# A change to a kernel

A Trainium2 kernel in raw Bass. Each change is traced through the code before it is run; then its result is given, and at the end why.

## The inputs

The reference program's inputs, by name, type and shape:

~~~text
x: float32 [2, 64, 1024]
ctx_4096: float32 [2, 1024, 1024]
L0_xattn_x1_scale: float32 [1]
L0_xattn_x1_zp: float32 [1]
L0_xattn_x2_scale: float32 [1]
L0_xattn_x2_zp: float32 [1]
L0_attn_Wq: float32 [1024, 1024]
L0_attn_Wk: float32 [256, 1024]
L0_attn_Wv: float32 [256, 1024]
L0_attn_Wo: float32 [1024, 1024]
L0_ffn_qweight: int8 [1024, 1024]
L0_ffn_scales: float32 [1024]
L0_ffn_bias: float32 [1024]
L0_ffn_lora_A: float32 [16, 1024]
L0_ffn_lora_B: float32 [1024, 16]
~~~

## The kernel

This version passes the check below.

~~~python
import struct
from contextlib import ExitStack
import concourse.bass as bass
from concourse import mybir
P = 128
B, T, E = 2, 64, 1024
KT = E // P
HALF = 512
HKV, DH = 8, 32
A, R = 2, 4
G = 4
LORA_R = 16
LORA_SCALE = 2.0
EPS = 1e-5
HIGH_BYTE = 0x64
HALF_BASE = 1024.0
HALF_FILL = struct.unpack("<f", bytes([0, HIGH_BYTE, 0, HIGH_BYTE]))[0]
WIDEN = [(0, slice(0, 4)), (0, slice(4, 8)), (1, slice(0, 4)), (1, slice(4, 8))]
FILLS = [(0, 4), (4, 4), (8, 4), (12, 4)]
UNITS = B * KT
WARM_A, WARM_B, WARM_0, WARM_1 = 9, 3, 2, 4
F32 = mybir.dt.float32
F32R = mybir.dt.float32r
BF16 = mybir.dt.bfloat16
F16 = mybir.dt.float16
U8 = mybir.dt.uint8
I8 = mybir.dt.int8
ALU = mybir.AluOpType
ACT = mybir.ActivationFunctionType
AX = mybir.AxisListType
PIECES = [(0, 2), (2, 2), (4, 4)]
OUT_PIECES = [(0, HALF // 2), (HALF // 2, HALF), (HALF + HALF // 2, HALF // 2)]
A_COLS = 2 * LORA_R
WO_PIECES = [(0, 2 * P), (2 * P, 4 * P), (6 * P, 2 * P)]
WO_PAD = 16
def unit(b, k):
    return k * B + b
C_ID, C_COS, C_SIN, C_MASK = 0, P, P + DH, P + 2 * DH
C_ALL = P + 2 * DH + T
S1, S2, Z1, Z2 = range(4)
def build(nc, x, ctx_in, params, consts, wk_in, wv_in, wq_in, wo_in, qwT, aT, bT, bias, scales, out):
    with ExitStack() as es:
        def sb(name, shape, dt):
            return es.enter_context(nc.sbuf_tensor(name, shape, dt))
        def sem(name):
            return es.enter_context(nc.semaphore(name))
        def at(name, address, shape, dt):
            return nc.alloc_sbuf_tensor_at(name, shape, dt, offset=address)
        banks = es.enter_context(nc.psum_tensor("bank", [P, 8 * HALF], F32))
        bank = [banks[:, i * HALF:(i + 1) * HALF] for i in range(8)]
        raw = sb("raw", [P, UNITS * E], F32)
        raw_at = nc.sbuf_base - 4 * UNITS * E
        turned = sb("turned", [P, 4 * E], F32)
        turned_at = nc.sbuf_base - 16 * E
        ctxq = sb("ctxq", [P, UNITS * E], F16)
        ctx_bytes = ctxq[:, :].bitcast(U8).rearrange("p (n two) -> p n two", two=2)
        wq = sb("wq", [P, 2, KT, HALF], F32)
        wq_at = nc.sbuf_base - 4 * KT * E
        wk = sb("wk", [P, KT, R * A * DH], F32)
        wv = sb("wv", [P, KT, R * A * DH], F32)
        cst = sb("cst", [P, C_ALL], F32)
        par = sb("par", [P, 4], F32)
        sc = sb("sc", [P, 9], F32)
        z_u8 = sb("z_u8", [P, 1], U8)
        xs = sb("xs", [P, E], F32)
        x0r = sb("x0r", [P, E], F32)
        x1 = sb("x1", [P, E], F32)
        x1c = sb("x1c", [P, E], F32)
        nrm = sb("nrm", [P, E], F32)
        nT = sb("nT", [P, KT, P], F32)
        y_u8 = sb("y_u8", [P, E], U8)
        warmb = sb("warmb", [P, HALF], BF16)
        q1 = sb("q1", [P, E], BF16)
        q1T = sb("q1T", [P, KT, P], BF16)
        shift_parts = sb("shift_parts", [P, 2, T], F16)
        identb = sb("identb", [P, P], BF16)
        maskb = sb("maskb", [P, G, T], BF16)
        stats = sb("stats", [P, 2, 6], F32)
        mv = sb("mv", [P, 2], F32)
        psum = sb("psum", [P, 3, 3], F32)
        mean = sb("mean", [P, 3], F32)
        sqsum = sb("sqsum", [P, 3], F32)
        rs = sb("rs", [P, 3, 5], F32)
        rot_tab = sb("rot_tab", [P, 2 * DH], F32)
        rowsum = sb("rowsum", [P, 2], F32)
        warm = sb("warm", [P, 1], F32)
        kr = sb("kr", [P, A * R * DH], F32)
        v2 = sb("v2", [P, B, A * R * DH], F32)
        kT = sb("kT", [P, A, P], F32)
        rmax = sb("rmax", [P, A, R, G], F32)
        rsum = sb("rsum", [P, A, R, G], F32)
        rinv = sb("rinv", [P, A, R, G], F32)
        ripS = x0r[:, :].rearrange("p (a i t) -> p a i t", a=A, i=G)
        rinvX = sb("rinvX", [P, A, HALF], F32)
        lora = sb("lora", [P, P], F32R)
        bTs = sb("bTs", [P, E], F32)
        aTs = sb("aTs", [P, KT, LORA_R], F32)
        wo_row = raw[:, 0:KT * (WO_PAD + E)].rearrange("p (k n) -> p k n", k=KT)
        wo, wo_sum = wo_row[:, :, WO_PAD:], wo_row[:, :, WO_PAD - 1]
        late_at = KT * (WO_PAD + E)
        late = raw[:, late_at:UNITS * E]
        qw_words = late[:, 0:2 * E].bitcast(mybir.dt.int32).rearrange("p (k n) -> p k n", k=KT)
        qw8 = late[:, 0:2 * E].bitcast(I8).rearrange("p (k n) -> p k n", k=KT)
        qwa = at("qwa", wq_at, [P, KT, A_COLS + E], F32R)
        aF, qwf = qwa[:, :, 0:A_COLS], qwa[:, :, A_COLS:A_COLS + E]
        n_hi, n_lo = (at(name, raw_at + 4 * (late_at + (2 + j) * E), [P, KT, P], F32R)
                      for j, name in enumerate(("n_hi", "n_lo")))
        dn4 = late[:, 4 * E:4 * E + P]
        bF = at("bF", turned_at + 12 * E, [P, E], F32R)
        scl = late[:, 5 * E:6 * E]
        bia = late[:, 6 * E:7 * E]
        unused = [q1[:, :], q1T[:, :, :].rearrange("p k t -> p (k t)")]
        att = ctxq[:, :].bitcast(F32)
        sS = att[:, 0:2048].rearrange("p (a r i t) -> p a r i t", a=A, r=R, i=G)
        eS = att[:, 2048:4096].rearrange("p (a r i t) -> p a r i t", a=A, r=R, i=G)
        pT = att[:, 4096:6144].rearrange("p (a r m t) -> p a r m t", a=A, r=R, m=2)
        qr = att[:, 6144:7168]
        rot = att[:, 7168:8192]
        qT = turned[:, 0:E].rearrange("p (k t) -> p k t", k=KT)
        cT = turned[:, E:2 * E].rearrange("p (k t) -> p k t", k=KT)
        base = turned[:, 2 * E:3 * E]
        outs = att[:, 0:E]
        sq_out = rot
        ident = cst[:, C_ID:C_ID + P]
        cos, sin = rot_tab[:, 0:DH], rot_tab[:, DH:2 * DH]
        XT = [None, [bank[0], bank[6], bank[1]], [bank[2], bank[3], bank[4]]]
        XP = [bank[2], bank[3]]
        QP, KP, VP = bank[7], bank[5], bank[6]
        KTP, QTP = bank[0], [bank[1], bank[7]]
        SCO = [bank[2], bank[3], bank[4], bank[5]]
        score_pairs = [banks[:, (2 + 2 * j) * HALF:(4 + 2 * j) * HALF].rearrange("p (r n) -> p r n", r=2)
                       for j in range(2)]
        PTP = [bank[2], bank[4]]
        CTP, RIP = [[bank[0], bank[1]], [bank[3], bank[5]]], [bank[6], bank[7]]
        WOP = [bank[0], bank[1], bank[6]]
        FFP = [bank[5], bank[7], bank[1]]
        LDP = bank[0]
        LUP = [bank[6], bank[2]]
        s_par, s_cst, s_x = sem("par_loaded"), sem("ident_loaded"), sem("x_loaded")
        s_tabs = sem("rotary_and_mask_loaded")
        s_ctx = [sem(f"ctx{c}_loaded") for c in range(KT + 1)]
        s_wq = [sem(f"wq{c}_loaded") for c in range(4)]
        s_wk, s_wv = sem("wk_loaded"), sem("wv_loaded")
        s_wo = [sem(f"wo{c}_loaded") for c in range(4)]
        s_qw, s_scl, s_bia = sem("qw_loaded"), sem("scales_loaded"), sem("bias_loaded")
        s_aT, s_bT = sem("aT_loaded"), sem("bT_loaded")
        s_out = sem("out_stored")
        s_warm = sem("warm_ready")
        s_wb = sem("keep_warm_operand_ready")
        s_sc = sem("scalars_step")
        s_cb = sem("bf16_ident_ready")
        s_mb = sem("bf16_mask_ready")
        s_parts = sem("zero_point_rest_split")
        s_bn = sem("bn_stats_done")
        s_mv = sem("mean_var_ready")
        s_var = sem("variance_ready")
        s_sd = sem("deviation_ready")
        s_nw = sem("newton_step")
        s_n0 = sem("x_normed")
        s_y = sem("q1_rounded")
        s_q1 = sem("q1_ready")
        s_row = sem("rowconst_ready")
        s_x0r = sem("x0r_ready")
        s_q1t = sem("q1_transposed")
        s_q1T = sem("q1T_ready")
        s_u8 = sem("ctx_rounded")
        s_u8a = sem("last_ctx_rounded_by_scalar")
        s_fill = [sem(f"high_bytes{c}_filled") for c in range(len(FILLS))]
        s_xp = sem("cross_product_done")
        s_x1 = sem("x1_ready")
        s_mean = sem("mean_ready")
        s_psum = sem("first_sums_added")
        s_cen = sem("centred")
        s_cena = sem("last_piece_centred")
        s_nt = sem("norm_transposed")
        s_nTa = sem("nT_first_half_ready")
        s_nTb = sem("nT_second_half_ready")
        s_sq = sem("squares_summed")
        s_tab = sem("rotation_tables_ready")
        s_q = sem("q_done")
        s_k = sem("k_done")
        s_v = sem("v_done")
        s_v2 = sem("v2_ready")
        s_rp = sem("rotation_products")
        s_rk = sem("rotated")
        s_qt = sem("q_transposed")
        s_qT = sem("qT_ready")
        s_kt = sem("k_transposed")
        s_kT = sem("kT_ready")
        s_s = sem("scores_done")
        s_max = sem("rowmax_ready")
        s_sub = sem("scores_shifted")
        s_exp = sem("exp_ready")
        s_pt = sem("exp_transposed")
        s_pT = sem("pT_ready")
        s_c = sem("attention_done")
        s_sum = sem("rowsum_ready")
        s_inv = sem("rinv_ready")
        s_rX = sem("rinvX_ready")
        s_rt = sem("rinv_transposed")
        s_rip = sem("rinv_transposed_copied")
        s_cT = sem("cT_ready")
        s_o = sem("wo_done")
        s_ws, s_wsv = sem("wo_rows_summed"), sem("first_wo_rows_summed")
        s_x1c = sem("x1_less_mean_ready")
        s_x2 = sem("x2_centred")
        s_x2b = sem("x2_plus_bias")
        s_qwf = sem("qwf_ready")
        s_aF, s_bh, s_bF = sem("aF_parts_ready"), sem("lora_B_high_ready"), sem("bF_parts_ready")
        s_hi, s_lo = sem("n_hi_ready"), sem("n_lo_ready")
        s_dn, s_ldT = sem("lora_down_spread"), sem("lora_down_transposed")
        s_lh, s_lora, s_lu = sem("lora_high_ready"), sem("lora_ready"), sem("lora_up_done")
        s_xl, s_ff, s_t, s_fin = sem("x2_plus_lora"), sem("ffn_done"), sem("scaled_ready"), sem("final_ready")
        block = es.enter_context(nc.Block())
        def halves():
            return [(h, slice(h * HALF, (h + 1) * HALF)) for h in range(2)]
        def ffn_out(j):
            at0 = A_COLS if j == 0 else 0
            return FFP[j][:, at0:at0 + OUT_PIECES[j][1]]
        def wide(piece):
            h, ks = piece
            cols = slice(h * HALF, (h + 1) * HALF)
            return qwf[:, ks, cols], qw8[:, ks, cols]
        def fill(engine, c):
            u0, n = FILLS[c]
            words = ctxq[:, u0 * E:(u0 + n) * E].bitcast(F32)
            engine.memset(words, HALF_FILL).then_inc(s_fill[c], 1)
        @block.sync
        def _(sp):
            sp.dma_start(xs[:, :], x).then_inc(s_x, 16)
            raw_v = raw[:, :].rearrange("p (k b n) -> p k b n", k=KT, b=B)
            for k in range(KT - 1):
                sp.dma_start(raw_v[:, k], ctx_in[k]).then_inc(s_ctx[k], 16)
            for h, cols in halves():
                sp.dma_start(raw_v[:, KT - 1, :, cols], ctx_in[KT - 1][:, :, cols]).then_inc(s_ctx[KT - 1 + h], 16)
            sp.dma_start(cst[:, P:C_ALL], consts[:, P:C_ALL]).then_inc(s_tabs, 16)
            sp.dma_start(wk[:, :, :], wk_in).then_inc(s_wk, 16)
            for c in range(4):
                h, kk = divmod(c, 2)
                ks = slice(4 * kk, 4 * kk + 4)
                sp.dma_start(wq[:, h, ks, :], wq_in[c]).then_inc(s_wq[c], 16)
                if c == 1:
                    sp.dma_start(wv[:, :, :], wv_in).then_inc(s_wv, 16)
            sp.wait_ge(s_u8, UNITS)
            sp.wait_ge(s_u8a, 2)
            for c in range(4):
                sp.dma_start(wo[:, 2 * c:2 * c + 2, :], wo_in[c]).then_inc(s_wo[c], 16)
                if c == 1:
                    sp.dma_start(aTs[:, :, :], aT.rearrange("p (k n) -> p k n", k=KT)).then_inc(s_aT, 16)
                    for j in range(P // LORA_R):
                        sp.dma_start(bTs[j * LORA_R:(j + 1) * LORA_R, :], bT).then_inc(s_bT, 16)
            sp.dma_start(qw_words, qwT.rearrange("(k p) n -> p k n", p=P)).then_inc(s_qw, 16)
            sp.dma_start(bia, bias.partition_broadcast(P)).then_inc(s_bia, 16)
            sp.dma_start(scl, scales.partition_broadcast(P)).then_inc(s_scl, 16)
            for j, (at0, n) in enumerate(OUT_PIECES):
                sp.wait_ge(s_fin, j + 1)
                sp.dma_start(out[:, at0:at0 + n], outs[:, at0:at0 + n]).then_inc(s_out, 16)
            sp.wait_ge(s_out, 16 * len(OUT_PIECES))
        @block.scalar
        def _(act):
            act.dma_start(par[:, :], params).then_inc(s_par, 16)
            act.dma_start(ident, consts[:, C_ID:C_ID + P]).then_inc(s_cst, 16)
            def deviation(i):
                act.wait_ge(s_var, i + 1)
                nc.scalar.activation(rs[:, i, 1:2], rs[:, i, 0:1], ACT.Sqrt).then_inc(s_sd, 1)
            def squares(i):
                if i == 1:
                    act.wait_ge(s_cen, 2)
                    act.wait_ge(s_cena, 1)
                else:
                    act.wait_ge(s_x2, len(WO_PIECES))
                nc.scalar.activation(sq_out, nrm[:, :], ACT.Square, accum_out=sqsum[:, i:i + 1]).then_inc(s_sq, 1)
            def centre_last(i, src):
                act.wait_ge(s_mean, i)
                nc.scalar.activation(nrm[:, HALF:E], src[:, HALF:E], ACT.Identity,
                                     bias=mean[:, i:i + 1]).then_inc(s_cena, 1)
            act.wait_ge(s_warm, 1)
            nc.scalar.activation(warm[:, :], warm[:, :], ACT.Sqrt).then_inc(s_warm, 1)
            deviation(0)
            act.wait_ge(s_y, 1)
            nc.scalar.activation(q1[:, :], y_u8[:, :], ACT.Identity, bias=sc[:, 3:4],
                                 accum_out=rowsum[:, 0:1]).then_inc(s_q1, 1)
            act.wait_ge(s_q1t, 1)
            nc.scalar.activation(q1T[:, :, :], XT[1][0][:, :].bitcast(BF16), ACT.Copy).then_inc(s_q1T, 1)
            act.wait_ge(s_fill[3], 1)
            u = unit(1, KT - 1)
            for h, cols in halves():
                act.wait_ge(s_ctx[KT - 1 + h], 16)
                nc.scalar.activation(ctx_bytes[:, u * E:(u + 1) * E, 0][:, cols], raw[:, u * E:(u + 1) * E][:, cols],
                                     ACT.Identity, scale=sc[:, 1:2], bias=par[:, Z2:Z2 + 1]).then_inc(s_u8a, 1)
            act.wait_ge(s_tabs, 16)
            nc.scalar.activation(maskb[:, :, :], cst[:, C_MASK:C_MASK + T].unsqueeze(1).to_broadcast([P, G, T]),
                                 ACT.Copy).then_inc(s_mb, 1)
            centre_last(1, x1)
            for j, (k, n) in enumerate(PIECES[0:2]):
                act.wait_ge(s_nt, j + 1)
                nc.scalar.activation(nT[:, k:k + n, :], XT[1][j][:, 0:n * P], ACT.Copy).then_inc(s_nTa, 1)
            squares(1)
            deviation(1)
            nc.scalar.activation(warm[:, :], warm[:, :], ACT.Exp).then_inc(s_warm, 1)
            act.wait_ge(s_kt, 1)
            nc.scalar.activation(kT[:, :, :], KTP[:, 0:2 * P], ACT.Copy).then_inc(s_kT, 1)
            def take_queries(a):
                act.wait_ge(s_qt, a + 1)
                nc.scalar.activation(qT[:, 4 * a:4 * a + 4, :], QTP[a][:, :], ACT.Copy).then_inc(s_qT, 1)
            def exponent(a, j):
                act.wait_ge(s_sub, 2 * a + j + 1)
                nc.scalar.activation(eS[:, a, 2 * j:2 * j + 2], sS[:, a, 2 * j:2 * j + 2], ACT.Exp,
                                     scale=float(DH) ** -0.5).then_inc(s_exp, 1)
            def take_pT(a, j):
                act.wait_ge(s_pt, 2 * a + j + 1)
                nc.scalar.activation(pT[:, a, 2 * j:2 * j + 2], PTP[j][:, :], ACT.Copy).then_inc(s_pT, 1)
            def take_inverse(a):
                act.wait_ge(s_rt, a + 1)
                nc.scalar.activation(ripS[:, a], RIP[a][:, :], ACT.Copy).then_inc(s_rip, 1)
            def sum_wo(k):
                act.wait_ge(s_wo[k // 2], 16)
                if k >= 4:
                    act.wait_ge(s_ws, k - 3)
                nc.scalar.activation(unused[k % 2], wo[:, k, :], ACT.Copy,
                                     accum_out=wo_sum[:, k:k + 1]).then_inc(s_ws, 1)
            take_queries(0)
            act.wait_ge(s_v, 1)
            act.wait_ge(s_nw, 8)
            for b in range(B):
                toks = slice(b * T, (b + 1) * T)
                for x in range(2):
                    nc.scalar.activation(v2[x * T:(x + 1) * T, b, :], VP[toks, 0:2 * P], ACT.Copy,
                                         scale=rs[toks, 1, 4:5]).then_inc(s_v2, 1)
            sum_wo(2)
            exponent(0, 0)
            exponent(0, 1)
            take_pT(0, 0)
            take_pT(0, 1)
            take_inverse(0)
            for k in (3, 4, 5):
                sum_wo(k)
            take_queries(1)
            for k in (6, 7):
                sum_wo(k)
            exponent(1, 0)
            exponent(1, 1)
            take_pT(1, 0)
            take_pT(1, 1)
            take_inverse(1)
            nc.scalar.activation(warm[:, :], warm[:, :], ACT.Sqrt).then_inc(s_warm, 1)
            act.wait_ge(s_qw, 16)
            nc.scalar.activation(*wide(WIDEN[3]), ACT.Copy).then_inc(s_qwf, 1)
            for j, (at0, n) in enumerate(WO_PIECES):
                act.wait_ge(s_nt, len(PIECES) + j + 1)
                nc.scalar.activation(n_hi[:, at0 // P:(at0 + n) // P, :], XT[2][j][:, 0:n], ACT.Copy).then_inc(s_hi, 1)
            squares(2)
            act.wait_ge(s_ff, 1)
            nc.scalar.activation(dn4.rearrange("p (c n) -> p c n", c=4),
                                 FFP[0][:, 0:A_COLS].unsqueeze(1).to_broadcast([P, 4, A_COLS]),
                                 ACT.Copy).then_inc(s_dn, 1)
            deviation(2)
            act.wait_ge(s_ldT, 1)
            nc.scalar.activation(lora[:, :], LDP[:, 0:P], ACT.Copy, scale=LORA_SCALE).then_inc(s_lh, 1)
        @block.gpsimd
        def _(pool):
            nc.gpsimd.memset(warmb[:, :], 1.0).then_inc(s_wb, 1)
            for c in (1, 2, 3):
                fill(nc.gpsimd, c)
            pool.wait_ge(s_row, 1)
            nc.gpsimd.tensor_scalar(x0r[:, :], xs[:, :], rowsum[:, 1:2], 0.0, ALU.add, ALU.add).then_inc(s_x0r, 1)
            pool.wait_ge(s_bT, 16 * (P // LORA_R))
            nc.gpsimd.tensor_copy(bF[:, :], bTs[:, :]).then_inc(s_bh, 1)
            pool.wait_ge(s_bh, 1)
            for q in (1, 3):
                rows = slice(q * P // 4, (q + 1) * P // 4)
                nc.gpsimd.tensor_tensor(bF[rows, :], bTs[rows, :], bF[rows, :], ALU.subtract).then_inc(s_bF, 1)
            pool.wait_ge(s_bF, 2)
            pool.wait_ge(s_rk, 3)
            pool.wait_ge(s_aT, 16)
            nc.gpsimd.tensor_copy(aF[:, :, 0:LORA_R], aTs[:, :, :]).then_inc(s_aF, 1)
            pool.wait_ge(s_aF, 1)
            nc.gpsimd.tensor_tensor(aF[:, :, LORA_R:A_COLS], aTs[:, :, :], aF[:, :, 0:LORA_R],
                                    ALU.subtract).then_inc(s_aF, 1)
            pool.wait_ge(s_qw, 16)
            for piece in WIDEN[:3]:
                nc.gpsimd.tensor_copy(*wide(piece)).then_inc(s_qwf, 1)
        @block.vector
        def _(dve):
            nc.vector.memset(warm[:, :], 1.0).then_inc(s_warm, 1)
            fill(nc.vector, 0)
            def newton(i):
                dve.wait_ge(s_sd, i + 1)
                nc.vector.reciprocal(rs[:, i, 2:3], rs[:, i, 1:2]).then_inc(s_nw, 1)
                dve.wait_ge(s_nw, 4 * i + 1)
                nc.vector.scalar_tensor_tensor(out=rs[:, i, 3:4], in0=rs[:, i, 2:3], scalar=rs[:, i, 0:1],
                                               in1=rs[:, i, 2:3], op0=ALU.mult, op1=ALU.mult).then_inc(s_nw, 1)
                dve.wait_ge(s_nw, 4 * i + 2)
                nc.vector.tensor_scalar(rs[:, i, 3:4], rs[:, i, 3:4], -0.5, 1.5, ALU.mult, ALU.add).then_inc(s_nw, 1)
                dve.wait_ge(s_nw, 4 * i + 3)
                nc.vector.tensor_tensor(rs[:, i, 4:5], rs[:, i, 3:4], rs[:, i, 2:3], ALU.mult).then_inc(s_nw, 1)
                dve.wait_ge(s_nw, 4 * i + 4)
            def centre(i, src, pieces):
                total = psum[:, i, 0:1]
                dve.wait_ge(s_x1, pieces)
                nc.vector.tensor_scalar(mean[:, i:i + 1], total, psum[:, i, pieces - 1:pieces], -1.0 / E,
                                        ALU.add, ALU.mult).then_inc(s_mean, 1)
                dve.wait_ge(s_mean, i)
                for k, n in PIECES[0:2]:
                    nc.vector.tensor_scalar(nrm[:, k * P:(k + n) * P], src[:, k * P:(k + n) * P], mean[:, i:i + 1],
                                            None, ALU.add).then_inc(s_cen, 1)
            def x2_centred(j):
                at0, n = WO_PIECES[j]
                cols = slice(at0, at0 + n)
                skip = 1 if j == 0 else 0
                dve.wait_ge(s_o, j + 1)
                nc.vector.tensor_tensor(nrm[:, cols], WOP[j][:, skip:skip + n], x1c[:, cols], ALU.add).then_inc(s_x2, 1)
            def split_low(j):
                k, n = WO_PIECES[j][0] // P, WO_PIECES[j][1] // P
                dve.wait_ge(s_hi, j + 1)
                nc.vector.tensor_tensor(n_lo[:, k:k + n, :], XT[2][j][:, 0:n * P].rearrange("p (k t) -> p k t", k=n),
                                        n_hi[:, k:k + n, :], ALU.subtract).then_inc(s_lo, 1)
            def variance(i):
                dve.wait_ge(s_sq, i)
                nc.vector.tensor_scalar(rs[:, i, 0:1], sqsum[:, i:i + 1], 1.0 / E, EPS,
                                        ALU.mult, ALU.add).then_inc(s_var, 1)
            dve.wait_ge(s_x, 16)
            for h, cols in halves():
                nc.vector.bn_stats(stats[:, h, :], xs[:, cols]).then_inc(s_bn, 1)
            dve.wait_ge(s_bn, 2)
            nc.vector.bn_aggr(mv[:, :], stats[:, :, :].rearrange("p a b -> p (a b)")).then_inc(s_mv, 1)
            dve.wait_ge(s_mv, 1)
            nc.vector.tensor_scalar(rs[:, 0, 0:1], mv[:, 1:2], EPS, None, ALU.add).then_inc(s_var, 1)
            dve.wait_ge(s_par, 16)
            nc.vector.reciprocal(sc[:, 0:2], par[:, S1:S2 + 1])
            nc.vector.tensor_copy(z_u8[:, :], par[:, Z1:Z1 + 1])
            nc.vector.tensor_tensor(sc[:, 2:3], par[:, S1:S1 + 1], par[:, S2:S2 + 1], ALU.mult)
            nc.vector.tensor_scalar(sc[:, 4:5], par[:, Z2:Z2 + 1], HALF_BASE, None, ALU.add).then_inc(s_sc, 1)
            dve.wait_ge(s_sc, 1)
            nc.vector.tensor_scalar(sc[:, 3:4], z_u8[:, :], -1.0, None, ALU.mult)
            nc.vector.tensor_scalar(sc[:, 6:7], sc[:, 4:5], sc[:, 2:3], -1.0, ALU.mult, ALU.mult).then_inc(s_sc, 1)
            dve.wait_ge(s_sc, 2)
            nc.vector.tensor_tensor(sc[:, 8:9], par[:, Z1:Z1 + 1], sc[:, 3:4], ALU.add).then_inc(s_sc, 1)
            dve.wait_ge(s_sc, 3)
            nc.vector.tensor_scalar(sc[:, 5:6], sc[:, 8:9], -1.0, None, ALU.mult)
            nc.vector.tensor_scalar(sc[:, 7:8], sc[:, 6:7], sc[:, 8:9], -float(E), ALU.mult, ALU.mult).then_inc(s_sc, 1)
            newton(0)
            nc.vector.tensor_scalar(nrm[:, :], xs[:, :], mv[:, 0:1], rs[:, 0, 4:5],
                                    ALU.subtract, ALU.mult).then_inc(s_n0, 1)
            dve.wait_ge(s_sc, 4)
            dve.wait_ge(s_n0, 1)
            nc.vector.tensor_scalar(y_u8[:, :], nrm[:, :], sc[:, 0:1], par[:, Z1:Z1 + 1],
                                    ALU.mult, ALU.add).then_inc(s_y, 1)
            dve.wait_ge(s_cst, 16)
            nc.vector.tensor_copy(identb[:, :], ident).then_inc(s_cb, 1)
            def quantise(u, cols):
                src = raw[:, u * E:(u + 1) * E]
                to = ctx_bytes[:, u * E:(u + 1) * E, 0]
                nc.vector.tensor_scalar(to[:, cols], src[:, cols], sc[:, 1:2], par[:, Z2:Z2 + 1],
                                        ALU.mult, ALU.add).then_inc(s_u8, 1)
            rest = sc[:, 5:6].to_broadcast([P, T])
            nc.vector.tensor_copy(shift_parts[:, 0, :], rest).then_inc(s_parts, 1)
            dve.wait_ge(s_parts, 1)
            nc.vector.tensor_tensor(shift_parts[:, 1, :], rest, shift_parts[:, 0, :], ALU.subtract).then_inc(s_parts, 1)
            for k in range(KT - 1):
                dve.wait_ge(s_ctx[k], 16)
                if k == 1:
                    dve.wait_ge(s_q1, 1)
                    nc.vector.tensor_scalar(rowsum[:, 1:2], rowsum[:, 0:1], sc[:, 6:7], sc[:, 7:8],
                                            ALU.mult, ALU.add).then_inc(s_row, 1)
                if k % 2 == 0:
                    dve.wait_ge(s_fill[k // 2], 1)
                for b in range(B):
                    quantise(unit(b, k), slice(0, E))
            for h, cols in halves():
                dve.wait_ge(s_ctx[KT - 1 + h], 16)
                quantise(unit(0, KT - 1), cols)
            dve.wait_ge(s_x0r, 1)
            for h, cols in halves():
                dve.wait_ge(s_xp, h + 1)
                nc.vector.scalar_tensor_tensor(out=x1[:, cols], in0=XP[h][:, :], scalar=sc[:, 2:3],
                                               in1=x0r[:, cols], op0=ALU.mult, op1=ALU.add,
                                               accum_out=psum[:, 1, h:h + 1]).then_inc(s_x1, 1)
            centre(1, x1, 2)
            dve.wait_ge(s_nt, 3)
            nc.vector.tensor_copy(nT[:, 4:8, :], XT[1][2][:, :].rearrange("p (k t) -> p k t", k=4)).then_inc(s_nTb, 1)
            variance(1)
            newton(1)
            dve.wait_ge(s_tabs, 16)
            nc.vector.tensor_scalar(rot_tab[:, :], cst[:, C_COS:C_COS + 2 * DH], rs[:, 1, 4:5], None,
                                    ALU.mult).then_inc(s_tab, 1)
            def rotate(n, src, dst, tmp, heads):
                s4 = src.rearrange("p (h d) -> p h d", d=DH)
                d3 = dst.rearrange("p (h d) -> p h d", d=DH)
                t3 = tmp.rearrange("p (h d) -> p h d", d=DH)
                hd = DH // 2
                nc.vector.tensor_tensor(d3, s4, cos.unsqueeze(1).to_broadcast([P, heads, DH]), ALU.mult)
                nc.vector.tensor_tensor(t3[:, :, 0:hd], s4[:, :, hd:DH],
                                        sin[:, 0:hd].unsqueeze(1).to_broadcast([P, heads, hd]), ALU.mult)
                nc.vector.tensor_tensor(t3[:, :, hd:DH], s4[:, :, 0:hd],
                                        sin[:, hd:DH].unsqueeze(1).to_broadcast([P, heads, hd]),
                                        ALU.mult).then_inc(s_rp, 1)
                dve.wait_ge(s_rp, n + 1)
                nc.vector.tensor_tensor(dst, dst, tmp, ALU.add).then_inc(s_rk, 1)
            dve.wait_ge(s_tab, 1)
            dve.wait_ge(s_k, 1)
            rotate(0, KP[:, 0:2 * P], kr[:, :], rot[:, HALF:HALF + 2 * P], 8)
            dve.wait_ge(s_q, 1)
            rotate(1, QP[:, :], qr[:, 0:HALF], rot[:, 0:HALF], 16)
            dve.wait_ge(s_wo[0], 16)
            for k in range(2):
                nc.vector.tensor_reduce(wo_sum[:, k:k + 1], wo[:, k, :], AX.X, ALU.add).then_inc(s_wsv, 1)
            def shift(a, j):
                n = 2 * a + j + 1
                dve.wait_ge(s_s, a + 1)
                s4 = score_pairs[j][:, :, 0:2 * P].rearrange("p r (i t) -> p r i t", i=G)
                top = rmax[:, a, 2 * j:2 * j + 2]
                nc.vector.tensor_reduce(top, s4, AX.X, ALU.max).then_inc(s_max, 1)
                dve.wait_ge(s_max, n)
                nc.vector.tensor_tensor(sS[:, a, 2 * j:2 * j + 2], s4, top.unsqueeze(3).to_broadcast([P, 2, G, T]),
                                        ALU.subtract).then_inc(s_sub, 1)
            def inverse_sums(a):
                for j in range(2):
                    dve.wait_ge(s_exp, 2 * a + j + 1)
                    nc.vector.tensor_reduce(rsum[:, a, 2 * j:2 * j + 2], eS[:, a, 2 * j:2 * j + 2], AX.X,
                                            ALU.add).then_inc(s_sum, 1)
                dve.wait_ge(s_sum, 2 * a + 2)
                nc.vector.reciprocal(rinv[:, a], rsum[:, a]).then_inc(s_inv, 1)
                dve.wait_ge(s_inv, a + 1)
                by_head = rinv[:, a].rearrange("p r i -> p i r").unsqueeze(3).to_broadcast([P, G, R, DH])
                nc.vector.tensor_copy(rinvX[:, a, :].rearrange("p (i r d) -> p i r d", i=G, d=DH),
                                      by_head).then_inc(s_rX, 1)
            def normalise(a):
                dve.wait_ge(s_c, a + 1)
                dve.wait_ge(s_rip, a + 1)
                for x in range(2):
                    nc.vector.tensor_tensor(cT[:, 4 * a + x:4 * a + 4:2, :],
                                            CTP[a][x][:, 0:2 * P].rearrange("p (m t) -> p m t", m=2),
                                            ripS[:, a, x:G:2, :], ALU.mult).then_inc(s_cT, 1)
            shift(0, 0)
            shift(0, 1)
            inverse_sums(0)
            normalise(0)
            dve.wait_ge(s_q, 2)
            rotate(2, QP[:, :], qr[:, HALF:E], rot[:, HALF:E], 16)
            shift(1, 0)
            shift(1, 1)
            inverse_sums(1)
            normalise(1)
            dve.wait_ge(s_o, 1)
            nc.vector.tensor_scalar(mean[:, 2:3], WOP[0][:, 0:1], -1.0 / E, mean[:, 1:2],
                                    ALU.mult, ALU.add).then_inc(s_mean, 1)
            dve.wait_ge(s_mean, 2)
            nc.vector.tensor_scalar(x1c[:, :], x1[:, :], mean[:, 2:3], None, ALU.add).then_inc(s_x1c, 1)
            dve.wait_ge(s_x1c, 1)
            x2_centred(0)
            x2_centred(1)
            def residual(x2_pieces, c0, c1):
                dve.wait_ge(s_x2, x2_pieces)
                nc.vector.scalar_tensor_tensor(out=base[:, c0:c1], in0=nrm[:, c0:c1], scalar=mean[:, 2:3],
                                               in1=bia[:, c0:c1], op0=ALU.subtract, op1=ALU.add).then_inc(s_x2b, 1)
            split_low(0)
            dve.wait_ge(s_bia, 16)
            residual(2, 0, 6 * P)
            x2_centred(2)
            split_low(1)
            split_low(2)
            residual(3, 6 * P, E)
            variance(2)
            newton(2)
            low = slice(P // 2, P)
            dve.wait_ge(s_lh, 1)
            nc.vector.scalar_tensor_tensor(out=lora[low, :], in0=LDP[low, 0:P], scalar=LORA_SCALE, in1=lora[low, :],
                                           op0=ALU.mult, op1=ALU.subtract).then_inc(s_lora, 1)
            def scaled(j):
                at0, n = OUT_PIECES[j]
                cols = slice(at0, at0 + n)
                dve.wait_ge(s_ff, j + 1)
                nc.vector.scalar_tensor_tensor(out=outs[:, cols], in0=ffn_out(j), scalar=rs[:, 2, 4:5],
                                               in1=scl[:, cols], op0=ALU.mult, op1=ALU.mult).then_inc(s_t, 1)
            def final(j):
                at0, n = OUT_PIECES[j]
                cols = slice(at0, at0 + n)
                dve.wait_ge(s_t, j + 1)
                dve.wait_ge(s_xl, 1 if at0 + n <= HALF else 2)
                nc.vector.tensor_tensor(outs[:, cols], outs[:, cols], base[:, cols], ALU.add).then_inc(s_fin, 1)
            def add_lora(h):
                cols = slice(h * HALF, (h + 1) * HALF)
                dve.wait_ge(s_x2b, h + 1)
                dve.wait_ge(s_lu, h + 1)
                nc.vector.scalar_tensor_tensor(out=base[:, cols], in0=LUP[h][:, :], scalar=rs[:, 2, 4:5],
                                               in1=base[:, cols], op0=ALU.mult, op1=ALU.add).then_inc(s_xl, 1)
            dve.wait_ge(s_scl, 16)
            scaled(0)
            add_lora(0)
            add_lora(1)
            final(0)
            for j in (1, 2):
                scaled(j)
                final(j)
        @block.tensor
        def _(pe):
            def keep_warm(n, spare):
                for _ in range(n):
                    nc.tensor.matmul(spare[:, 0:HALF], warmb[:, 0:P], warmb[:, :], start=True, stop=True)
            pe.wait_ge(s_wb, 1)
            pe.wait_ge(s_bn, 2)
            keep_warm(WARM_A, bank[7])
            pe.wait_ge(s_cb, 1)
            pe.wait_ge(s_q1, 1)
            q1p = XT[1][0][:, :].bitcast(BF16)
            for k in range(KT):
                last = nc.tensor.transpose(q1p[:, k * P:(k + 1) * P], q1[:, k * P:(k + 1) * P], identb[:, :])
            last.then_inc(s_q1t, 1)
            keep_warm(WARM_B, bank[7])
            pe.wait_ge(s_q1T, 1)
            pe.wait_ge(s_parts, 2)
            def cross(k, h):
                for n, lhsT in enumerate((lambda toks: shift_parts[:, 0, :], lambda toks: shift_parts[:, 1, :],
                                          lambda toks: q1T[:, k, toks])):
                    for b in range(B):
                        toks = slice(b * T, (b + 1) * T)
                        at0 = unit(b, k) * E + h * HALF
                        last = nc.tensor.matmul(XP[h][toks, :], lhsT(toks), ctxq[:, at0:at0 + HALF],
                                                start=(k == 0 and n == 0), stop=(k == KT - 1 and n == 2))
                if k == KT - 1:
                    last.then_inc(s_xp, 1)
            for k in range(KT - 2):
                pe.wait_ge(s_u8, B * (k + 1))
                for h in range(2):
                    cross(k, h)
            keep_warm(WARM_0, bank[6])
            pe.wait_ge(s_u8, B * (KT - 1))
            for h in range(2):
                cross(KT - 2, h)
                pe.wait_ge(s_u8, B * (KT - 1) + 1 + h)
                pe.wait_ge(s_u8a, 1 + h)
                cross(KT - 1, h)
            pe.wait_ge(s_cst, 16)
            keep_warm(WARM_1, bank[6])
            def transpose_centred():
                for j, (k, n) in enumerate(PIECES):
                    if j < 2:
                        pe.wait_ge(s_cen, j + 1)
                    else:
                        pe.wait_ge(s_cena, 1)
                    for m in range(n):
                        last = nc.tensor.transpose(XT[1][j][:, m * P:(m + 1) * P], nrm[:, (k + m) * P:(k + m + 1) * P],
                                                   ident)
                    last.then_inc(s_nt, 1)
            def project(dst, weight, k0, k1):
                for k in range(k0, k1):
                    last = nc.tensor.matmul(dst, nT[:, k, :], weight(k), start=(k == 0), stop=(k == KT - 1))
                return last
            def open_scores(r):
                nc.tensor.matmul(SCO[r][:, 0:2 * P], identb[:, :], maskb[:, :, :].rearrange("p i t -> p (i t)"),
                                 start=True, stop=False, skip_group_check=True)
            def queries(a, k0, k1):
                return project(QP[:, :], lambda k: wq[:, a, k, :], k0, k1)
            def transpose_queries(a):
                for i in range(G):
                    last = nc.tensor.transpose(QTP[a][:, i * P:(i + 1) * P],
                                               qr[:, (4 * a + i) * P:(4 * a + i + 1) * P], ident)
                last.then_inc(s_qt, 1)
            def scores(a):
                for pair in range(2):
                    for i in range(G):
                        for b in range(B):
                            for r in range(2 * pair, 2 * pair + 2):
                                rows, toks = slice(r * DH, (r + 1) * DH), slice(b * T, (b + 1) * T)
                                last = nc.tensor.matmul(SCO[r][toks, i * T:(i + 1) * T], qT[rows, 4 * a + i, toks],
                                                        kT[rows, a, toks], start=False, stop=True,
                                                        skip_group_check=True)
                last.then_inc(s_s, 1)
            def transpose_exp(a, j):
                pe.wait_ge(s_exp, 2 * a + j + 1)
                for r in range(2):
                    for m in range(2):
                        block = eS[:, a, 2 * j + r, 2 * m:2 * m + 2].rearrange("p x t -> p (x t)")
                        last = nc.tensor.transpose(PTP[j][:, (2 * r + m) * P:(2 * r + m + 1) * P], block, ident)
                last.then_inc(s_pt, 1)
            def attend(a):
                pe.wait_ge(s_pT, 2 * a + 2)
                for b in range(B):
                    toks = slice(b * T, (b + 1) * T)
                    for r in range(R):
                        heads = slice(a * P + r * DH, a * P + (r + 1) * DH)
                        for x in range(2):
                            rows = slice(x * T, (x + 1) * T)
                            dst = CTP[a][x][r * DH:(r + 1) * DH, 0:2 * P].rearrange("p (m t) -> p m t", m=2)
                            last = nc.tensor.matmul(dst[:, :, toks], v2[rows, b, heads], pT[rows, a, r, :, toks],
                                                    start=(b == 0), stop=True, skip_group_check=True)
                last.then_inc(s_c, 1)
            def transpose_inverse(a):
                pe.wait_ge(s_rX, a + 1)
                for i in range(G):
                    last = nc.tensor.transpose(RIP[a][:, i * P:(i + 1) * P], rinvX[:, a, i * P:(i + 1) * P], ident)
                last.then_inc(s_rt, 1)
            def output(a, j, k0, k1):
                at0, n = WO_PIECES[j]
                row0 = WO_PAD + at0
                if j == 0:
                    pe.wait_ge(s_wsv, 2)
                    pe.wait_ge(s_ws, 4 * a + 2)
                    row0, n = row0 - 1, n + 1
                for i in range(k0, k1):
                    k = 4 * a + (0, 2, 1, 3)[i]
                    if a == 1 and j == 0 and i in (0, 2):
                        pe.wait_ge(s_cT, 3 + i // 2)
                    last = nc.tensor.matmul(WOP[j][:, 0:n], cT[:, k, :], wo_row[:, k, row0:row0 + n],
                                            start=(k == 0), stop=(k == KT - 1))
                if 4 * a + k1 == KT:
                    last.then_inc(s_o, 1)
            def transpose_x2(j):
                k, n = WO_PIECES[j][0] // P, WO_PIECES[j][1] // P
                pe.wait_ge(s_x2, j + 1)
                for m in range(n):
                    last = nc.tensor.transpose(XT[2][j][:, m * P:(m + 1) * P], nrm[:, (k + m) * P:(k + m + 1) * P],
                                               ident)
                last.then_inc(s_nt, 1)
            pe.wait_ge(s_mb, 1)
            for h in range(2):
                pe.wait_ge(s_x1, h + 1)
                open_scores(h)
            transpose_centred()
            pe.wait_ge(s_wk, 16)
            for j, (k, n) in enumerate(PIECES[0:2]):
                pe.wait_ge(s_nTa, j + 1)
                project(KP[:, 0:2 * P], lambda k: wk[:, k, :], k, k + n)
            pe.wait_ge(s_nTb, 1)
            project(KP[:, 0:2 * P], lambda k: wk[:, k, :], 4, KT).then_inc(s_k, 1)
            pe.wait_ge(s_wq[0], 16)
            queries(0, 0, 4)
            pe.wait_ge(s_wq[1], 16)
            queries(0, 4, KT).then_inc(s_q, 1)
            pe.wait_ge(s_rk, 1)
            for a in range(A):
                last = nc.tensor.transpose(KTP[:, a * P:(a + 1) * P], kr[:, a * P:(a + 1) * P], ident)
            last.then_inc(s_kt, 1)
            pe.wait_ge(s_wv, 16)
            project(VP[:, 0:2 * P], lambda k: wv[:, k, :], 0, KT).then_inc(s_v, 1)
            pe.wait_ge(s_rk, 2)
            transpose_queries(0)
            pe.wait_ge(s_wq[2], 16)
            queries(1, 0, 1)
            for r in (2, 3):
                open_scores(r)
            pe.wait_ge(s_kT, 1)
            pe.wait_ge(s_qT, 1)
            scores(0)
            queries(1, 1, 4)
            transpose_exp(0, 0)
            pe.wait_ge(s_wq[3], 16)
            queries(1, 4, 5)
            transpose_exp(0, 1)
            queries(1, 5, 6)
            transpose_inverse(0)
            pe.wait_ge(s_v2, 2 * B)
            attend(0)
            queries(1, 6, KT).then_inc(s_q, 1)
            pe.wait_ge(s_cT, 2)
            for c in range(2):
                pe.wait_ge(s_wo[c], 16)
            output(0, 1, 0, 2)
            output(0, 2, 0, 1)
            pe.wait_ge(s_rk, 3)
            transpose_queries(1)
            for r in range(R):
                open_scores(r)
            output(0, 2, 1, 2)
            pe.wait_ge(s_qT, 2)
            scores(1)
            output(0, 1, 2, 4)
            output(0, 2, 2, 3)
            transpose_exp(1, 0)
            output(0, 2, 3, 4)
            transpose_exp(1, 1)
            output(0, 0, 0, 2)
            transpose_inverse(1)
            attend(1)
            output(0, 0, 2, 4)
            for c in (2, 3):
                pe.wait_ge(s_wo[c], 16)
            output(1, 0, 0, 4)
            output(1, 1, 0, 4)
            transpose_x2(0)
            output(1, 2, 0, 2)
            transpose_x2(1)
            output(1, 2, 2, 4)
            def product(n, src, j, k0, k1):
                at0, cols = OUT_PIECES[j]
                first = at0 if j == 0 else at0 + A_COLS
                width = cols + A_COLS if j == 0 else cols
                for k in range(k0, k1):
                    last = nc.tensor.matmul(FFP[j][:, 0:width], src[:, k, :], qwa[:, k, first:first + width],
                                            start=(n == 0 and k == 0), stop=(n == 1 and k == KT - 1))
                if n == 1 and k1 == KT:
                    last.then_inc(s_ff, 1)
            pe.wait_ge(s_qwf, 4)
            pe.wait_ge(s_aF, 2)
            pe.wait_ge(s_hi, 2)
            product(0, n_hi, 0, 0, 4)
            transpose_x2(2)
            product(0, n_hi, 0, 4, 6)
            pe.wait_ge(s_lo, 2)
            product(1, n_lo, 0, 0, 6)
            pe.wait_ge(s_hi, 3)
            product(0, n_hi, 0, 6, KT)
            pe.wait_ge(s_lo, 3)
            product(1, n_lo, 0, 6, KT)
            product(0, n_hi, 1, 0, 2)
            pe.wait_ge(s_dn, 1)
            nc.tensor.transpose(LDP[:, 0:P], dn4, ident).then_inc(s_ldT, 1)
            product(0, n_hi, 1, 2, 6)
            pe.wait_ge(s_bF, 2)
            pe.wait_ge(s_lora, 1)
            for h, cols in halves():
                nc.tensor.matmul(LUP[h][:, :], lora[:, :], bF[:, cols], start=True, stop=True).then_inc(s_lu, 1)
            product(0, n_hi, 1, 6, KT)
            product(1, n_lo, 1, 0, KT)
            product(0, n_hi, 2, 0, KT)
            product(1, n_lo, 2, 0, KT)
def _rope_tables(np):
    f = np.float32
    inv = (f(1.0) / f(500000.0) ** (np.arange(0, DH, 2, dtype=f) / f(DH))).astype(f)
    wavelen = f(2.0 * np.pi) / inv
    ctx_len, hi, lo, factor = 2048, 4.0, 1.0, 32.0
    cut_lo, cut_hi = ctx_len / hi, ctx_len / lo
    base = np.where(wavelen > cut_hi, inv / f(factor), inv).astype(f)
    smooth = (f(ctx_len) / wavelen - f(lo)) / f(hi - lo)
    smoothed = (f(1.0) - smooth) * base / f(factor) + smooth * base
    medium = ~(wavelen < cut_hi) & ~(wavelen > cut_lo)
    inv = np.where(medium, smoothed, base).astype(f)
    ang = np.arange(T, dtype=f)[:, None] * inv[None, :]
    c, s = np.cos(ang).astype(f), np.sin(ang).astype(f)
    return np.concatenate([c, c], 1), np.concatenate([-s, s], 1)
def kernel(**inputs):
    import numpy as _np
    import concourse.bacc as _bacc
    from concourse import mybir as _mybir
    from concourse.bass_utils import run_bass_kernel_spmd as _run
    f = _np.float32
    cos, sin = _rope_tables(_np)
    mask = _np.where(_np.tril(_np.ones((T, T), bool)), f(0), f(-1e30)).astype(f)
    consts = _np.concatenate([_np.eye(P, dtype=f)] + [_np.tile(t, (B, 1)) for t in (cos, sin, mask)], 1)
    def rows(n):
        return _np.asarray(inputs[n])
    params = _np.stack([_np.broadcast_to(rows("L0_xattn_" + n).reshape(1), (P,))
                        for n in ("x1_scale", "x2_scale", "x1_zp", "x2_zp")], 1)
    perm = _np.arange(E).reshape(A, R, G, DH).transpose(0, 2, 1, 3).reshape(-1)
    def by_tile(w):
        return w.reshape(KT, P, -1).transpose(1, 0, 2)
    arrays = {
        "x": rows("x").reshape(P, E),
        "ctx": rows("ctx_4096").reshape(B, KT, P, E).transpose(1, 2, 0, 3),
        "params": params,
        "consts": consts,
        "wk": by_tile(rows("L0_attn_Wk").T),
        "wv": by_tile(rows("L0_attn_Wv").T),
        "wq": rows("L0_attn_Wq")[perm].T.reshape(2, 4, P, 2, HALF).transpose(3, 0, 2, 1, 4).reshape(4, P, 4, HALF),
        "wo": rows("L0_attn_Wo").T[perm].reshape(4, 2, P, E).transpose(0, 2, 1, 3),
        "qwT": _np.ascontiguousarray(rows("L0_ffn_qweight").T).view(_np.int32),
        "aT": rows("L0_ffn_lora_A").T.reshape(KT, P, LORA_R).transpose(1, 0, 2).reshape(P, KT * LORA_R),
        "bT": rows("L0_ffn_lora_B").T,
        "bias": rows("L0_ffn_bias").reshape(E),
        "scales": rows("L0_ffn_scales").reshape(E),
    }
    arrays = {k + "_dram": _np.ascontiguousarray(v) for k, v in arrays.items()}
    nc = _bacc.Bacc("TRN2", target_bir_lowering=False, num_devices=1)
    args = [nc.dram_tensor(k, v.shape, _mybir.dt.from_np(v.dtype), kind="ExternalInput").ap()
            for k, v in arrays.items()]
    out = nc.dram_tensor("out_dram", (P, E), F32, kind="ExternalOutput").ap()
    build(nc, *args, out)
    r = _run(nc, [arrays], core_ids=[0])
    return r.results[0]["out_dram"].reshape(B, T, E)
~~~

## The check

Each version is built for the chip and then run in the instruction-level simulator with its race detector on. The run must end, and the outputs must be finite and agree with the reference within bounds. A version can fail by a data race, a semaphore race, a deadlock, NaN or inf, wrong values, a read of memory that it has not written, or a refusal by the build. The simulator fills memory that was never written with NaN and refuses most reads of bytes that still belong to an earlier tile.

## Change 1, to the kernel above

~~~diff
--- before.py
+++ after.py
@@ -29,6 +29,7 @@
 ACT = mybir.ActivationFunctionType
 AX = mybir.AxisListType
 PIECES = [(0, 2), (2, 2), (4, 4)]
+LAST_PIECES = [slice(0, HALF), slice(HALF, HALF + 2 * P), slice(HALF + 2 * P, E)]
 OUT_PIECES = [(0, HALF // 2), (HALF // 2, HALF), (HALF + HALF // 2, HALF // 2)]
 A_COLS = 2 * LORA_R
 WO_PIECES = [(0, 2 * P), (2 * P, 4 * P), (6 * P, 2 * P)]
@@ -124,7 +125,7 @@
         ident = cst[:, C_ID:C_ID + P]
         cos, sin = rot_tab[:, 0:DH], rot_tab[:, DH:2 * DH]
         XT = [None, [bank[0], bank[6], bank[1]], [bank[2], bank[3], bank[4]]]
-        XP = [bank[2], bank[3]]
+        XP = [bank[2], bank[3], bank[4]]
         QP, KP, VP = bank[7], bank[5], bank[6]
         KTP, QTP = bank[0], [bank[1], bank[7]]
         SCO = [bank[2], bank[3], bank[4], bank[5]]
@@ -138,7 +139,7 @@
         LUP = [bank[6], bank[2]]
         s_par, s_cst, s_x = sem("par_loaded"), sem("ident_loaded"), sem("x_loaded")
         s_tabs = sem("rotary_and_mask_loaded")
-        s_ctx = [sem(f"ctx{c}_loaded") for c in range(KT + 1)]
+        s_ctx = [sem(f"ctx{c}_loaded") for c in range(KT - 1 + len(LAST_PIECES))]
         s_wq = [sem(f"wq{c}_loaded") for c in range(4)]
         s_wk, s_wv = sem("wk_loaded"), sem("wv_loaded")
         s_wo = [sem(f"wo{c}_loaded") for c in range(4)]
@@ -231,8 +232,8 @@
             raw_v = raw[:, :].rearrange("p (k b n) -> p k b n", k=KT, b=B)
             for k in range(KT - 1):
                 sp.dma_start(raw_v[:, k], ctx_in[k]).then_inc(s_ctx[k], 16)
-            for h, cols in halves():
-                sp.dma_start(raw_v[:, KT - 1, :, cols], ctx_in[KT - 1][:, :, cols]).then_inc(s_ctx[KT - 1 + h], 16)
+            for j, cols in enumerate(LAST_PIECES):
+                sp.dma_start(raw_v[:, KT - 1, :, cols], ctx_in[KT - 1][:, :, cols]).then_inc(s_ctx[KT - 1 + j], 16)
             sp.dma_start(cst[:, P:C_ALL], consts[:, P:C_ALL]).then_inc(s_tabs, 16)
             sp.dma_start(wk[:, :, :], wk_in).then_inc(s_wk, 16)
             for c in range(4):
@@ -241,8 +242,8 @@
                 sp.dma_start(wq[:, h, ks, :], wq_in[c]).then_inc(s_wq[c], 16)
                 if c == 1:
                     sp.dma_start(wv[:, :, :], wv_in).then_inc(s_wv, 16)
-            sp.wait_ge(s_u8, UNITS)
-            sp.wait_ge(s_u8a, 2)
+            sp.wait_ge(s_u8, B * (KT - 1) + len(LAST_PIECES))
+            sp.wait_ge(s_u8a, len(LAST_PIECES))
             for c in range(4):
                 sp.dma_start(wo[:, 2 * c:2 * c + 2, :], wo_in[c]).then_inc(s_wo[c], 16)
                 if c == 1:
@@ -284,8 +285,8 @@
             nc.scalar.activation(q1T[:, :, :], XT[1][0][:, :].bitcast(BF16), ACT.Copy).then_inc(s_q1T, 1)
             act.wait_ge(s_fill[3], 1)
             u = unit(1, KT - 1)
-            for h, cols in halves():
-                act.wait_ge(s_ctx[KT - 1 + h], 16)
+            for j, cols in enumerate(LAST_PIECES):
+                act.wait_ge(s_ctx[KT - 1 + j], 16)
                 nc.scalar.activation(ctx_bytes[:, u * E:(u + 1) * E, 0][:, cols], raw[:, u * E:(u + 1) * E][:, cols],
                                      ACT.Identity, scale=sc[:, 1:2], bias=par[:, Z2:Z2 + 1]).then_inc(s_u8a, 1)
             act.wait_ge(s_tabs, 16)
@@ -396,7 +397,8 @@
                 nc.vector.tensor_tensor(rs[:, i, 4:5], rs[:, i, 3:4], rs[:, i, 2:3], ALU.mult).then_inc(s_nw, 1)
                 dve.wait_ge(s_nw, 4 * i + 4)
             def centre(i, src, pieces):
-                total = psum[:, i, 0:1]
+                total = psum[:, 0, 0:1]
+                dve.wait_ge(s_psum, 1)
                 dve.wait_ge(s_x1, pieces)
                 nc.vector.tensor_scalar(mean[:, i:i + 1], total, psum[:, i, pieces - 1:pieces], -1.0 / E,
                                         ALU.add, ALU.mult).then_inc(s_mean, 1)
@@ -467,16 +469,19 @@
                     dve.wait_ge(s_fill[k // 2], 1)
                 for b in range(B):
                     quantise(unit(b, k), slice(0, E))
-            for h, cols in halves():
-                dve.wait_ge(s_ctx[KT - 1 + h], 16)
+            for j, cols in enumerate(LAST_PIECES):
+                dve.wait_ge(s_ctx[KT - 1 + j], 16)
                 quantise(unit(0, KT - 1), cols)
             dve.wait_ge(s_x0r, 1)
-            for h, cols in halves():
-                dve.wait_ge(s_xp, h + 1)
-                nc.vector.scalar_tensor_tensor(out=x1[:, cols], in0=XP[h][:, :], scalar=sc[:, 2:3],
+            for j, cols in enumerate(LAST_PIECES):
+                dve.wait_ge(s_xp, j + 1)
+                nc.vector.scalar_tensor_tensor(out=x1[:, cols], in0=XP[j][:, 0:cols.stop - cols.start], scalar=sc[:, 2:3],
                                                in1=x0r[:, cols], op0=ALU.mult, op1=ALU.add,
-                                               accum_out=psum[:, 1, h:h + 1]).then_inc(s_x1, 1)
-            centre(1, x1, 2)
+                                               accum_out=psum[:, 1, j:j + 1]).then_inc(s_x1, 1)
+                if j == 1:
+                    dve.wait_ge(s_x1, 2)
+                    nc.vector.tensor_tensor(psum[:, 0, 0:1], psum[:, 1, 0:1], psum[:, 1, 1:2], ALU.add).then_inc(s_psum, 1)
+            centre(1, x1, 3)
             dve.wait_ge(s_nt, 3)
             nc.vector.tensor_copy(nT[:, 4:8, :], XT[1][2][:, :].rearrange("p (k t) -> p k t", k=4)).then_inc(s_nTb, 1)
             variance(1)
@@ -610,27 +615,28 @@
             keep_warm(WARM_B, bank[7])
             pe.wait_ge(s_q1T, 1)
             pe.wait_ge(s_parts, 2)
-            def cross(k, h):
+            def cross(k, j):
+                c0, c1 = LAST_PIECES[j].start, LAST_PIECES[j].stop
                 for n, lhsT in enumerate((lambda toks: shift_parts[:, 0, :], lambda toks: shift_parts[:, 1, :],
                                           lambda toks: q1T[:, k, toks])):
                     for b in range(B):
                         toks = slice(b * T, (b + 1) * T)
-                        at0 = unit(b, k) * E + h * HALF
-                        last = nc.tensor.matmul(XP[h][toks, :], lhsT(toks), ctxq[:, at0:at0 + HALF],
+                        at0 = unit(b, k) * E
+                        last = nc.tensor.matmul(XP[j][toks, 0:c1 - c0], lhsT(toks), ctxq[:, at0 + c0:at0 + c1],
                                                 start=(k == 0 and n == 0), stop=(k == KT - 1 and n == 2))
                 if k == KT - 1:
                     last.then_inc(s_xp, 1)
             for k in range(KT - 2):
                 pe.wait_ge(s_u8, B * (k + 1))
-                for h in range(2):
-                    cross(k, h)
+                for j in range(len(LAST_PIECES)):
+                    cross(k, j)
             keep_warm(WARM_0, bank[6])
             pe.wait_ge(s_u8, B * (KT - 1))
-            for h in range(2):
-                cross(KT - 2, h)
-                pe.wait_ge(s_u8, B * (KT - 1) + 1 + h)
-                pe.wait_ge(s_u8a, 1 + h)
-                cross(KT - 1, h)
+            for j in range(len(LAST_PIECES)):
+                cross(KT - 2, j)
+                pe.wait_ge(s_u8, B * (KT - 1) + 1 + j)
+                pe.wait_ge(s_u8a, 1 + j)
+                cross(KT - 1, j)
             pe.wait_ge(s_cst, 16)
             keep_warm(WARM_1, bank[6])
             def transpose_centred():
@@ -715,7 +721,7 @@
                 last.then_inc(s_nt, 1)
             pe.wait_ge(s_mb, 1)
             for h in range(2):
-                pe.wait_ge(s_x1, h + 1)
+                pe.wait_ge(s_x1, 1 + 2 * h)
                 open_scores(h)
             transpose_centred()
             pe.wait_ge(s_wk, 16)
~~~

### Trace

1. The diff, hunk by hunk.
 - `LAST_PIECES`: columns 0:512, 512:768, 768:1024.
 - `XP` gains `bank[4]`.
 - `s_ctx` grows to KT-1+3 = 10 semaphores.
 - sync: last context tile loaded in three DMAs; `s_u8` and `s_u8a` waits change.
 - scalar: last unit rounded in three pieces.
 - `centre`: `total` moves to `psum[:, 0, 0:1]`, with a wait on `s_psum`.
 - vector: three quantise pieces, three x1 pieces, one added `tensor_tensor` with `s_psum`, `centre(1, x1, 3)`.
 - tensor: `cross(k, j)` over three pieces and three banks; the tail loop has three trips.
 - tensor: `open_scores(h)` waits `s_x1` at 1 + 2h.

2. Names and shapes. `LAST_PIECES` stands after `HALF`, `P` and `E`. `s_psum = sem("first_sums_added")` is already declared, so its use needs no new line. One extra semaphore is created; the listing creates roughly a hundred, against 256 in the Trainium skill's overview. No SBUF tensor grows.

3. Context loads. k = 0..6 use `s_ctx[0..6]`; the pieces use `s_ctx[7]`, `[8]`, `[9]`, each with one DMA and a full 16. For j = 1 the destination `raw_v[:, 7, :, 512:768]` is [128, 2, 256] and the source `ctx_in[7][:, :, 512:768]` is the same. Partitions come from dim 0. Vector and scalar both wait `s_ctx[KT - 1 + j]` at 16 before reading these columns, so no read can precede its data.

4. Rounding counts. Vector: seven k values times two units give 14 increments, then three pieces give 17. The sync wait is `B * (KT - 1) + len(LAST_PIECES)` = 17. Scalar gives 3 and the wait is 3. Does the `wo` DMA still start only after all reads of `raw`? Unit 14 is covered by `s_u8` = 17, unit 15 by `s_u8a` = 3, and earlier units by 14. Closed. The old 16 would have been too low, and no wait on `UNITS` remains.

5. Bytes in `ctxq`. Vector writes low bytes of unit 14, scalar those of unit 15 (`unit(1, 7)` = 15). The high bytes come from `s_fill[3]`, units 12 to 15, awaited by scalar before its loop and by vector at k = 6. Later pieces go to other columns than those PE is reading.

6. PE, ordinary trips. k = 0: wait `s_u8` ≥ 2, then `cross(0, 0)`, `cross(0, 1)`, `cross(0, 2)`. For j = 2, c0 = 768 and c1 = 1024; the output is `bank[4][toks, 0:256]` and the moving operand is `ctxq[:, at0 + 768:at0 + 1024]`, 256 fp16 columns. Both widths agree, and 512 is the maximum. k = 3 waits for 8 and covers units 6 and 7. k = 5 waits for 12 and is the last of this loop, since KT-2 = 6.

7. Accumulation flags. Does a second start clear a live sum? `start=(k == 0 and n == 0)` fires for b = 0 on partitions 0:64 and b = 1 on 64:128. The Trainium skill's PSUM page says the clear covers the bank times the written quadrants; these are quadrants 0-1 and 2-3, so neither touches the other. Each column piece has its own bank, so the separate starts for j = 1 and j = 2 cannot clear each other either. Had both 256-wide pieces shared bank 3, j = 2 would have cleared the bits of j = 1; the third bank removes that.

8. PE tail. After `s_u8` ≥ 14: `cross(6, 0)`, wait 15 and `s_u8a` 1, `cross(7, 0)`; then wait 16 and 2; then 17 and 3. Columns 512:768 of units 14 and 15 are exactly the second pieces. Each `cross(7, j)` raises `s_xp`, total 3. `keep_warm` writes bank 6, not an XP bank.

9. Bank 4 before and after. Is anything live there early? `XT[1]` is banks 0, 6, 1, and the warm matmuls use 7 and 6. Later users are `SCO[2]`, `PTP[1]` and `XT[2][2]`. The first is `open_scores(2)`, issued on PE long after its `s_x1` ≥ 3 wait. Vector's read of `XP[2]` precedes that third increment, so it is ordered.

10. Vector x1 pieces. j = 0 waits `s_xp` 1 and reads 512 columns of bank 2 while PE writes banks 3 and 4. j = 1 waits 2 and reads bank 3 while PE writes bank 4. j = 2 waits 3. The widths of `XP[j][:, 0:cols.stop - cols.start]`, `x1[:, cols]` and `x0r[:, cols]` match: 512, 256, 256. The input from PSUM is a single tensor, which is legal.

11. `open_scores`. h = 0 overwrites bank 2 after `s_x1` ≥ 1, the read of bank 2 being done. h = 1 overwrites bank 3 after `s_x1` ≥ 3; piece 1, the reader of bank 3, is done at 2. Can a PE write meet the vector read of bank 3 or 4? `open_scores(0)` touches only bank 2. No collision. The columns of bank 3 beyond 255 stay unwritten in this phase, but no XP read reaches them and the scores use 0:256.

12. The added add. At j = 1 vector waits `s_x1` ≥ 2, then reads `psum[:, 1, 0:1]` and `psum[:, 1, 1:2]` and writes `psum[:, 0, 0:1]`. The Trainium skill's Vector page warns that the DRAIN does not make a same-engine read-after-write safe. The wait supplies the order on the producers, and `dve.wait_ge(s_psum, 1)` in `centre` supplies it on the sum. The next piece writes `psum[:, 1, 2:3]`, a different word. `psum` is [P, 3, 3], so index 2 is in range. All operands are [P, 1] fp32 in SBUF from partition 0.

13. `centre(1, x1, 3)`: waits `s_psum` 1 and `s_x1` 3; mean = (p0 + p1 + p2) · (-1/1024), from `psum[:, 0, 0:1]` and `psum[:, i, 2:3]`. Every column is counted once. Is there a call with i = 2, where index 0 would be wrong? Only `centre(1, ...)` is called; `mean[:, 2:3]` comes from `WOP[0]`. Closed.

14. Reader of x1 on scalar: `centre_last` waits `s_mean` ≥ 1, issued after vector saw `s_x1` = 3, so columns 512:1024 are complete. `transpose_centred` still waits on `s_cen` and `s_cena`, whose counts are unchanged.

15. Hang check. PE needs 17 and 3 roundings, which need only DMAs and fills. Vector's third x1 needs `s_xp` 3, reached before PE waits on `s_x1`. `s_psum` is raised before its wait. Each of `s_x1`, `s_xp`, `s_u8` and `s_u8a` is raised by one engine only, so no other increment can meet those waits.

16. Weighing. No fault was found. The riskiest access is the new bank 4 group with its read, next to reopening bank 3. It is closed by `pe.wait_ge(s_x1, 1 + 2 * h)`, which gives 3 for h = 1. Counts, widths, flags and the three-part mean agree, so the forecast is a pass.

Verdict before the run: it passes the check (chance of passing: 95 in 100).

### Result

The version passed the check.

## Why change 1 passed

A near version failed with a data race:

~~~text
PsumBankConflict: PSUM bank conflict (core 0): DVE READ(bank) and the earlier PE WRITE(bank) both use PSUM bank 3, partitions 0-31, and nothing orders them: the earlier instruction is PE instruction #123 and engine DVE is only synchronized with PE instructions through #118.
Prior Instruction I-587 :  PE Matmult out=[dt.float32@bank_set+1792:[[4096, 64], [1, 256]]] in=[dt.float16@ctxq_set+15104:[[16384, 128], [1, 256]], dt.bfloat16@q1T_set+896:[[1024, 128], [1, 64]]] start_tensor_calc=False stop_tensor_calc=True tile_size=(128, 64) tile_position=(0, 0) 
[cut]
~~~

From that version to this one (the hunks that bear on the fault; one other is left out):

~~~diff
--- before.py
+++ after.py
@@ -126,5 +126,5 @@
         cos, sin = rot_tab[:, 0:DH], rot_tab[:, DH:2 * DH]
         XT = [None, [bank[0], bank[6], bank[1]], [bank[2], bank[3], bank[4]]]
-        XP = [bank[2], bank[3]]
+        XP = [bank[2], bank[3], bank[4]]
         QP, KP, VP = bank[7], bank[5], bank[6]
         KTP, QTP = bank[0], [bank[1], bank[7]]
@@ -479,5 +476,5 @@
             for j, cols in enumerate(LAST_PIECES):
                 dve.wait_ge(s_xp, j + 1)
-                nc.vector.scalar_tensor_tensor(out=x1[:, cols], in0=xp_piece(j), scalar=sc[:, 2:3],
+                nc.vector.scalar_tensor_tensor(out=x1[:, cols], in0=XP[j][:, 0:cols.stop - cols.start], scalar=sc[:, 2:3],
                                                in1=x0r[:, cols], op0=ALU.mult, op1=ALU.add,
                                                accum_out=psum[:, 1, j:j + 1]).then_inc(s_x1, 1)
@@ -619,28 +616,26 @@
             pe.wait_ge(s_q1T, 1)
             pe.wait_ge(s_parts, 2)
-            def cross(k, h, c0=0, c1=HALF):
+            def cross(k, j):
+                c0, c1 = LAST_PIECES[j].start, LAST_PIECES[j].stop
                 for n, lhsT in enumerate((lambda toks: shift_parts[:, 0, :], lambda toks: shift_parts[:, 1, :],
                                           lambda toks: q1T[:, k, toks])):
                     for b in range(B):
                         toks = slice(b * T, (b + 1) * T)
-                        at0 = unit(b, k) * E + h * HALF
-                        last = nc.tensor.matmul(XP[h][toks, c0:c1], lhsT(toks), ctxq[:, at0 + c0:at0 + c1],
-                                                start=(k == 0 and n == 0),
-                                                stop=(k == KT - 1 and n == 2 and c1 == HALF))
+                        at0 = unit(b, k) * E
+                        last = nc.tensor.matmul(XP[j][toks, 0:c1 - c0], lhsT(toks), ctxq[:, at0 + c0:at0 + c1],
+                                                start=(k == 0 and n == 0), stop=(k == KT - 1 and n == 2))
                 if k == KT - 1:
                     last.then_inc(s_xp, 1)
             for k in range(KT - 2):
                 pe.wait_ge(s_u8, B * (k + 1))
-                for h in range(2):
-                    cross(k, h)
+                for j in range(len(LAST_PIECES)):
+                    cross(k, j)
             keep_warm(WARM_0, bank[6])
             pe.wait_ge(s_u8, B * (KT - 1))
-            for j, cols in enumerate(LAST_PIECES):
-                h, c0 = divmod(cols.start, HALF)
-                if c0 == 0:
-                    cross(KT - 2, h)
+            for j in range(len(LAST_PIECES)):
+                cross(KT - 2, j)
                 pe.wait_ge(s_u8, B * (KT - 1) + 1 + j)
                 pe.wait_ge(s_u8a, 1 + j)
-                cross(KT - 1, h, c0, c0 + cols.stop - cols.start)
+                cross(KT - 1, j)
             pe.wait_ge(s_cst, 16)
             keep_warm(WARM_1, bank[6])
~~~

The place most easily broken is the split of columns 512:1024 into two separately consumed pieces. Vector reads piece 1 after `dve.wait_ge(s_xp, j + 1)` with j = 1, while PE goes on to `cross(6, 2)` and `cross(7, 2)`, which need only the rounding counts. What keeps this right is `XP = [bank[2], bank[3], bank[4]]` with `XP[j][toks, 0:c1 - c0]` on PE and `XP[j][:, 0:cols.stop - cols.start]` on vector: the read is in bank 3, the writes in bank 4.

The near version wrote `XP[h][toks, c0:c1]` with h = 1 for both pieces. Its message names a PE write at `bank_set+1792`, which is 3 · 512 + 256: bank 3, second 256 columns, partitions 0-63. Its operand `ctxq_set+15104` is 14 · 1024 + 768, unit 14's last piece. DVE was synchronized only through PE #118, the write was #123, six matmuls per piece: the DVE read is likely the x1 read of piece 1. The columns were disjoint, but the PSUM page forbids two engines in one bank × quadrant at once, whichever bytes they touch.

Reopening the banks is ordered by `pe.wait_ge(s_x1, 1 + 2 * h)`: 1 for bank 2, 3 for bank 3. The three-part mean is ordered by the `s_x1` ≥ 2, `s_psum` ≥ 1 and `s_x1` ≥ 3 waits.

The trace in hindsight. The forecast was right. Step 10 decided it: vector "reads bank 3 while PE writes bank 4". Step 7 justified the third bank only by the clearing of written bits; the near version's message shows the collision it also prevents, which step 10 covers. One statement is false: step 15 says the roundings "need only DMAs and fills", but vector also waits `s_q1` at k = 1, and scalar waits `s_y` and PE's `s_q1t` before its roundings. These close no cycle, because PE raises `s_q1t` before it waits for any rounding count. The pass settles in the simulator the bank ordering and the counts 17, 3 and 3. Step 2's "roughly a hundred" was an estimate of the semaphores, and the build accepted them. The same bank separation on a chip was not run.

To carry over. When an accumulated output is split so that one engine reads a finished piece while TensorE still writes the next, check that the pieces lie in different PSUM banks (or quadrants), since disjoint columns of one bank still collide.
